# A change to a kernel

A Trainium2 kernel in raw Bass. Each change is traced through the code before it is run; then its result is given, and at the end why.

## The inputs

From the reference program:

~~~python
kernel_name = 'mk_sandwich_d2_jaxref_r8_7d4318'
~~~

The reference program's inputs, by name, type and shape:

~~~text
L0_attn_hidden_states: float32 [4, 256, 512]
L0_attn_W_in: float32 [2048, 512]
L0_attn_conv_w: float32 [1024, 4]
L0_attn_conv_b: float32 [1024]
L0_attn_W_x: float32 [64, 1024]
L0_attn_W_dt: float32 [1024, 32]
L0_attn_b_dt: float32 [1024]
L0_attn_A_log: float32 [1024, 16]
L0_attn_D: float32 [1024]
L0_attn_W_out: float32 [512, 1024]
L0_ffn_gate_w: int32 [1376, 512]
L0_ffn_gate_s: float32 [1376]
L0_ffn_up_w: int32 [1376, 512]
L0_ffn_up_s: float32 [1376]
L0_ffn_down_w: int32 [512, 1376]
L0_ffn_down_s: float32 [512]
L1_attn_Wq: float32 [4096, 512]
L1_attn_Wkr: float32 [512, 512]
L1_attn_Wdk: float32 [512, 512]
L1_attn_Wupk: float32 [512, 512]
L1_attn_Wupv: float32 [1024, 512]
L1_attn_Wo: float32 [512, 4096]
L1_ffn_w1: float32 [1792, 512]
L1_ffn_mean_w1: float32 [1792, 512]
L1_ffn_w2: float32 [512, 1792]
L1_ffn_mean_w2: float32 [512, 1792]
L1_ffn_w3: float32 [1792, 512]
L1_ffn_mean_w3: float32 [1792, 512]
~~~

## The kernel

This version passes the check below. Parts that the changes do not touch are left out, as marked.

~~~python
import numpy as np
import concourse.bass as bass
from concourse import mybir
F32 = mybir.dt.float32
F32R = mybir.dt.float32r
I32 = mybir.dt.int32
ALU = mybir.AluOpType
ACT = mybir.ActivationFunctionType
AX_X = mybir.AxisListType.X
P = 128
BATCH, SEQ, DM = 4, 256, 512
TOK = BATCH * SEQ
TT = TOK // P
KM = DM // P
HALF = 512
D_IN, N_ST, K_CONV, RANK = 1024, 16, 4, 32
KI = D_IN // P
NX = RANK + 2 * N_ST
# ... lines 19 to 21 left out
HEADS, GROUPS, HD = 32, 8, 128
HPG = HEADS // GROUPS
# ... lines 24 to 29 left out
C_ID, C_COS, C_SIN = 0, P, P + SEQ
C_COSK, C_SINK, C_MASK, C_END = P + 2 * SEQ, P + 3 * SEQ, P + 4 * SEQ, 2 * P + 4 * SEQ
V_CW = 0
V_CB = V_CW + KI * K_CONV
V_BDT = V_CB + KI
V_AL = V_BDT + KI
V_D = V_AL + BATCH * KI * N_ST
V_END = V_D + BATCH * KI
N_SUMS = 8
KB = 1024
# ... lines 40 to 48 left out
class Stretches:
    def __init__(self, nc, *stretches):
        self.places = [Places(nc, f"stretch{i}", a, b) for i, (a, b) in enumerate(stretches)]
# ... lines 52 to 66 left out
def at_least(eng, sem, value):
    if isinstance(value, int) and value <= 0:
        return
    eng.wait_ge(sem, value)
# ... lines 71 to 80 left out
def exists(i, n):
    return not isinstance(i, int) or 0 <= i < n
# ... lines 83 to 86 left out
def cols(i, width):
    return bass.ds(i * width, width)
# ... lines 89 to 107 left out
def finish_phase(nc, tag, M, place, K, hidden=None, gate=None, w_raw=None, acc=None,
                 out_scale=None, last_out=None, norm_only=False, ahead=(), x_loads=()):
    signals = Signals(nc)
    sem = lambda n: signals(f"{tag}_{n}")
# ... lines 112 to 130 left out
    ident = M.const[:, C_ID:C_ID + P]
    ps_y = [M.ps[:, i, :] for i in range(2)]
    ps_t = [M.ps[:, 2 + i, :] for i in range(2)]
    store = last_out is not None
    lag = 1 if norm_only else 2
    def y_of(t, s):
        if not proj:
            return acc[:, bass.ds(t, 1), :].rearrange("p a c -> p (a c)")
        return tmp[:, :] if out_scale is not None else ps_y[s]
    def x_of(t):
        return M.x[:, t, :]
    with nc.Block() as block:
        @block.sync
        def _(sp):
            for i, (_, dst, src) in enumerate(x_loads):
# ... lines 146 to 156 left out
        def _(pe):
            def transposes(t, s):
                at_least(pe, xn_ready, t + 1)
                at_least(pe, x_lo, t - 1)
                for c in range(KM):
                    mm = nc.tensor.transpose(ps_t[s][:, c * P:(c + 1) * P], xn[s][:, c * P:(c + 1) * P], ident)
                mm.then_inc(transposed, 1)
            def step(t, s):
                if proj and t < TT:
# ... lines 166 to 168 left out
                    for k in range(K):
                        if isinstance(t, int) and t == 0:
                            pe.wait_ge(split_w, k + 1)
                            pe.wait_ge(split_wl, k + 1)
                        nc.tensor.matmul(ps_y[s], hh[s][:, k, :], wh[:, k, :], start=(k == 0), stop=False)
                        nc.tensor.matmul(ps_y[s], hh[s][:, k, :], wl[:, k, :], start=False, stop=False)
                        mm = nc.tensor.matmul(ps_y[s], hl[s][:, k, :], wh[:, k, :], start=False, stop=(k == K - 1))
                    mm.then_inc(y_ready, 1)
# ... lines 177 to 204 left out
        def _(pool):
            def gating(t, s):
                if gate is not None and t < TT:
                    at_least(pool, h_lo, t - 1)
                    nc.gpsimd.tensor_tensor(hg[s][:, :, :], hidden(t, s), gate(t, s),
                                            ALU.mult).then_inc(gated, 1)
# ... lines 211 to 238 left out
        def _(dve):
            def x_norm(t, s):
                at_least(dve, x_rstd, t + 1)
                at_least(dve, transposed, t - 1)
                nc.vector.tensor_scalar(xn[s][:, :], x_of(t), small[:, s, 22:23], small[:, s, 25:26],
                                        ALU.subtract, ALU.mult).then_inc(xn_ready, 1)
# ... lines 245 to 248 left out
            def y_moments_of(t, s):
# ... lines 250 to 252 left out
                if out_scale is not None:
                    at_least(dve, x_new, t)
                    nc.vector.tensor_tensor(y, ps_y[s], out_scale[:, :], ALU.mult).then_inc(scaled, 1)
# ... lines 256 to 260 left out
                nc.vector.tensor_scalar(small[:, s, 8:9], small[:, s, 7:8], LN_EPS, None, ALU.add).then_inc(y_var, 1)
            def residual(t, s):
                at_least(dve, y_rstd, t + 1)
                at_least(dve, x_new, t)
                nc.vector.tensor_scalar(tmp[:, :], y_of(t, s), small[:, s, 6:7], small[:, s, 9:10],
                                        ALU.subtract, ALU.mult).then_inc(y_normed, 1)
                at_least(dve, y_normed, t + 1)
                nc.vector.tensor_tensor(x_of(t), x_of(t), tmp[:, :], ALU.add).then_inc(x_new, 1)
            def x_moments_of(t, s):
                if not norm_only:
                    at_least(dve, x_new, t + 1)
                for i, (first, _, _) in enumerate(x_loads):
# ... lines 273 to 279 left out
                nc.vector.tensor_scalar(small[:, s, 24:25], small[:, s, 23:24], LN_EPS, None, ALU.add).then_inc(x_var, 1)
# ... lines 281 to 303 left out
def widen_phase(nc, tag, M, place, F, kind, raw_dram, base_dram=None, hidden=None,
                x_conv=None, gate=None, scales=None, coeff=None, second=None, diff=None, raw=None, base=None, ahead=()):
    signals = Signals(nc)
    sem = lambda n: signals(f"{tag}_{n}")
# ... lines 308 to 328 left out
    ps = [[M.ps[:, 4 * s + 2 * a:4 * s + 2 * a + 2, :].rearrange("p a c -> p (a c)") for a in range(2)] for s in range(2)]
    with nc.Block() as block:
        @block.sync
        def _(sp):
            def step(f, s):
                at_least(sp, w_full if kind == "diff" else w_lo, f - 1)
                if not (isinstance(f, int) and f < 2):
# ... lines 336 to 338 left out
                if diff is not None and exists(f, N_SUMS):
                    at_least(sp, d_abs, f * 3 - 3)
                    for a, (w, m) in enumerate(diff["pairs"]):
# ... lines 342 to 351 left out
        def _(pe):
            def step(f, s):
# ... lines 354 to 357 left out
                for a in range(2):
                    for k in range(KM):
                        for w, x in ((wh, M.xh), (wh, M.xl), (wl, M.xh)):
                            for h in range(2):
                                mm = nc.tensor.matmul(ps[s][a][:, h * HALF:(h + 1) * HALF], w[s][:, a, k, :],
# ... lines 363 to 365 left out
                    mm.then_inc(prod, 1)
            paired_steps(pe, F, step)
        @block.scalar
        def _(act):
# ... lines 370 to 380 left out
            def differences(f, s):
                for a in range(3):
                    at_least(act, d_sub, 3 * f + a + 1)
                    nc.scalar.activation(dw[s][:, a, :], dw[s][:, a, :], ACT.Abs,
                                         accum_out=diff["sums"][:, a, bass.ds(f, 1)]).then_inc(d_abs, 1)
            def step(f, s):
# ... lines 387 to 390 left out
                if kind == "ssm":
                    at_least(act, prod, 2 * f + 1)
                    at_least(act, first_done, f - 1)
                    nc.scalar.activation(mid[s][:, :], ps[s][0], ACT.Identity, bias=M.vec[:, bass.ds(f + V_CB, 1)],
                                         scale=M.vec[:, bass.ds(f * K_CONV + V_CW + K_CONV - 1, 1)]).then_inc(tap, 1)
                    at_least(act, prod, 2 * f + 2)
                    nc.scalar.activation(gate[:, :, cols(f, SEQ)], by_batch(ps[s][1]),
# ... lines 398 to 401 left out
                else:
# ... lines 403 to 405 left out
                    sc = scales[0][:, bass.ds(f, 1)] if kind == "int" else 1.0
                    nc.scalar.activation(m[:, :], ps[s][0], ACT.Silu, scale=sc).then_inc(first_done, 1)
# ... lines 408 to 436 left out
        def _(dve):
# ... lines 438 to 440 left out
            def whole(f, s):
                at_least(dve, w_sign, f + 1)
                for a, lo, hi in ((0, 0, WC // 2), (1, WC // 2, WC), (2, WC, RC)):
                    src = full[s][:, lo:hi]
                    dst = second[0][:, bass.ds(f, 1), :].rearrange("p a c -> p (a c)") if a == 2 else src
                    ins = nc.vector.scalar_tensor_tensor(dst, src, coeff[:, a:a + 1], base[s][:, lo:hi], ALU.mult, ALU.add)
                ins.then_inc(w_full, 1)
            def step(f, s):
# ... lines 449 to 452 left out
                if kind == "ssm":
                    m = mid[s][:, :].rearrange("p (b t) -> p b t", b=BATCH)
                    src = ps[s][0].rearrange("p (b t) -> p b t", b=BATCH)
                    for j in range(1, K_CONV):
                        at_least(dve, tap, 4 * f + j)
                        nc.vector.scalar_tensor_tensor(m[:, :, j:SEQ], src[:, :, 0:SEQ - j],
                                                       M.vec[:, bass.ds(f * K_CONV + V_CW + K_CONV - 1 - j, 1)],
                                                       m[:, :, j:SEQ], ALU.mult, ALU.add).then_inc(tap, 1)
                else:
                    at_least(dve, prod, 2 * f + 2)
                    at_least(dve, first_done, f + 1)
                    sc = scales[1][:, bass.ds(f, 1)] if kind == "int" else 1.0
                    nc.vector.scalar_tensor_tensor(hidden[:, bass.ds(f, 1), :].rearrange("p a c -> p (a c)"), ps[s][1],
                                                   sc, mid[s % len(mid)][:, :], ALU.mult, ALU.mult).then_inc(second_done, 1)
# ... lines 467 to 474 left out
def ssm_parameters(nc, M, place, x_conv, dt, bc_dram, wx, wdt, block_mean, bm, cm):
    signals = Signals(nc)
    sem = lambda n: signals(f"par_{n}")
# ... lines 478 to 487 left out
    ps_x = M.ps[0:NX, 0:2, :].rearrange("p a c -> p (a c)")
    ps_m = M.ps[0:NX, 2:4, :].rearrange("p a c -> p (a c)")
    ps_dt = [M.ps[:, 4 + 2 * s:6 + 2 * s, :].rearrange("p a c -> p (a c)") for s in range(2)]
    with nc.Block() as block:
        @block.sync
        def _(sp):
            sp.wait_ge(normed, 2)
            for b in range(BATCH):
                sp.dma_start(bc_dram[b, :, :], ssm[RANK:NX, b * SEQ:(b + 1) * SEQ]).then_inc(stored, 16)
            sp.wait_ge(stored, 16 * BATCH)
            sp.dma_start(bm[:, :, :], bc_dram[0:1, 0:N_ST, :].broadcast_to((P, N_ST, SEQ))).then_inc(loaded, 16)
            sp.dma_start(cm[:, :, :], bc_dram[0:1, N_ST:2 * N_ST, :].broadcast_to((P, N_ST, SEQ))).then_inc(loaded, 16)
            sp.wait_ge(loaded, 32)
        @block.tensor
        def _(pe):
            def mean(h):
                pe.wait_ge(squared, h + 1)
                nc.tensor.matmul(ps_m[:, h * HALF:(h + 1) * HALF], block_mean[:, :],
                                 sq[:, h * HALF:(h + 1) * HALF], start=True, stop=True).then_inc(mean_ready, 1)
            for h in range(2):
                for k in range(KI):
                    mm = nc.tensor.matmul(ps_x[:, h * HALF:(h + 1) * HALF], wx[:, k, :],
                                          x_conv[:, 2 * h:2 * h + 2, k * SEQ:(k + 1) * SEQ],
                                          start=(k == 0), stop=(k == KI - 1))
                mm.then_inc(raw_ready, 1)
                if h == 1:
                    mean(0)
            mean(1)
            pe.wait_ge(pad_zero, 1)
            pe.wait_ge(normed, 2)
            for f in range(KI):
                at_least(pe, magnitude, f - 1)
                at_least(pe, positive, f - 1)
                for h in range(2):
                    mm = nc.tensor.matmul(ps_dt[f % 2][:, h * HALF:(h + 1) * HALF], wdt[:, f * P:(f + 1) * P],
                                          ssm[:, h * HALF:(h + 1) * HALF], start=True, stop=True)
                mm.then_inc(pre, 1)
        @block.scalar
        def _(act):
            nc.scalar.activation(M.vec[:, V_AL:V_D], M.vec[:, V_AL:V_D], ACT.Exp).then_inc(a_exp, 1)
            for h in range(2):
                act.wait_ge(raw_ready, h + 1)
                half = slice(h * HALF, (h + 1) * HALF)
                nc.scalar.activation(sq[:, half], ps_x[:, half], ACT.Square).then_inc(squared, 1)
                nc.scalar.activation(raw[:, half], ps_x[:, half], ACT.Copy).then_inc(kept, 1)
                act.wait_ge(eps_added, h + 1)
                nc.scalar.activation(sq[:, half], sq[:, half], ACT.Sqrt).then_inc(rooted, 1)
            for f in range(KI):
                act.wait_ge(pre, f + 1)
                nc.scalar.activation(log1p[:, f * TOK:(f + 1) * TOK], ps_dt[f % 2], ACT.Abs,
                                     bias=M.vec[:, V_BDT + f:V_BDT + f + 1]).then_inc(magnitude, 1)
                act.wait_ge(magnitude, f + 1)
                nc.scalar.activation(log1p[:, f * TOK:(f + 1) * TOK], log1p[:, f * TOK:(f + 1) * TOK],
                                     ACT.Exp, scale=-1.0).then_inc(exped, 1)
            for f in range(KI):
                act.wait_ge(exped, f + 1)
                nc.scalar.activation(log1p[:, f * TOK:(f + 1) * TOK], log1p[:, f * TOK:(f + 1) * TOK],
                                     ACT.Ln, bias=1.0).then_inc(logged, 1)
        @block.vector
        def _(dve):
            nc.vector.memset(ssm[NX:P, :], 0.0).then_inc(pad_zero, 1)
            dve.wait_ge(a_exp, 1)
            nc.vector.tensor_scalar(M.vec[:, V_AL:V_D], M.vec[:, V_AL:V_D], -1.0, None, ALU.mult).then_inc(a_done, 1)
            for h in range(2):
                half = slice(h * HALF, (h + 1) * HALF)
                dve.wait_ge(mean_ready, h + 1)
                nc.vector.tensor_scalar(sq[:, half], ps_m[:, half], RMS_EPS, None, ALU.add).then_inc(eps_added, 1)
                dve.wait_ge(rooted, h + 1)
                nc.vector.reciprocal(sq[:, half], sq[:, half]).then_inc(inverse, 1)
                dve.wait_ge(inverse, h + 1)
                dve.wait_ge(kept, h + 1)
                nc.vector.tensor_tensor(ssm[0:NX, half], raw[:, half], sq[:, half], ALU.mult).then_inc(normed, 1)
            for f in range(KI):
                dve.wait_ge(magnitude, f + 1)
                bias = M.vec[:, V_BDT + f:V_BDT + f + 1]
                nc.vector.tensor_scalar(dt[:, :, f * SEQ:(f + 1) * SEQ], by_batch(ps_dt[f % 2]), bias, 0.0,
                                        ALU.add, ALU.max).then_inc(positive, 1)
            for f in range(KI):
                dve.wait_ge(logged, f + 1)
                dve.wait_ge(positive, f + 1)
                part = dt[:, :, f * SEQ:(f + 1) * SEQ]
                nc.vector.tensor_tensor(part, part, by_batch(log1p[:, f * TOK:(f + 1) * TOK]), ALU.add).then_inc(dt_done, 1)
    signals.close()
# ... lines 571 to 593 stand in the diff
            body(0, j)
        with eng.Fori(1, BATCH) as b:
            with eng.Fori(0, KI // 2) as j:
                body(b, j)
    with nc.Block() as block:
        @block.sync
        def _(sp):
            def load(b):
                for h in range(2):
                    at_least(sp, inflow_in, b * 2 * KI - 1 + h)
# ... lines 604 to 610 stand in the diff
            with sp.Fori(1, BATCH) as b:
                load(b)
            sp.wait_ge(w_in, 16)
# ... lines 614 to 619 stand in the diff
                    at_least(pool, inflow_in, s * 2 - 2)
                    nc.gpsimd.tensor_tensor(u[r][:, :], flat_dt[:, cols(s, SEQ)], flat_x[:, cols(s, SEQ)],
                                            ALU.mult).then_inc(u_ready, 1)
                    pool.wait_ge(u_ready, s + 1)
                    for h in range(2):
                        at_least(pool, b_in[h], b * 16)
                        pool.wait_ge(slots_free, s * 2 + h + 1)
                        nc.gpsimd.tensor_tensor(slot[2 * r + h].rearrange("p (n t) -> p n t", n=NH),
# ... lines 628 to 634 stand in the diff
            def finish(s, r):
                nc.scalar.activation(flat_x[:, cols(s, SEQ)], ps_y[r], ACT.Copy).then_inc(finished, 1)
            def body(b, j):
                for r in range(2):
# ... lines 639 to 688 stand in the diff
                for r in range(2):
                    s = b * KI + j * 2 + r
# ... lines 691 to 703 stand in the diff
    signals = Signals(nc)
    sem = lambda n: signals(f"kv_{n}")
    R = ROPE_HALF
    NF, VC = 3 * KM, GROUPS * HD
    BUFS = 4
    kinds = ["latent"] * KM + ["rotated", "plain"] * KM
    items = [("step", f) for f in range(NF)]
    for k in range(KM):
        items.insert(6 + 3 * k, ("values", k))
    RING = 3
    raw_in, q_in = [sem(f"raw_in{i}") for i in range(RING)], sem("query_weights_in")
    q_hi, q_lo = sem("query_weights_hi"), sem("query_weights_lo")
    w_hi, w_lo, prod = sem("w_hi"), sem("w_lo"), sem("products")
    plain_act, plain_dve, v_kept = sem("plain_kept_act"), sem("plain_kept_dve"), sem("values_kept")
    c_hi, c_lo = sem("c_hi"), sem("c_lo")
    turned_done, sine_done, cosine_done, rotated = sem("turned"), sem("sine"), sem("cosine"), sem("rotated")
    rows, total, coeff_done = sem("diff_rows"), sem("diff_total"), sem("coeff_done")
    vwh, vwl = place("vwh", [P, KM, VC], F32R), place("vwl", [P, KM, VC], F32R)
    wh = [place(f"wh{i}", [P, KM * P], F32R) for i in range(RING)]
    wl = [place(f"wl{i}", [P, KM * P], F32R) for i in range(RING)]
    turned = [spare(f"turned{i}", [P, TOK]) for i in range(2)]
    direct = [spare(f"direct{i}", [P, TOK]) for i in range(2)]
    table = lambda c: M.const[:, c:c + SEQ].rearrange("p (b t) -> p b t", b=1).broadcast_to((P, BATCH, SEQ))
    ps = [M.ps[:, 2 * s:2 * s + 2, :].rearrange("p a c -> p (a c)") for s in range(BUFS)]
    item_of = {it: n for n, it in enumerate(items)}
    def weight(it):
        kind, i = items[it]
        if kind == "step":
            return raw[it % RING][:, 0:KM * P], wh[i % RING][:, :], wl[i % RING][:, :]
        return raw[it % RING][:, :], vwh[:, i, :], vwl[:, i, :]
    with nc.Block() as block:
        @block.sync
        def _(sp):
            for it, (kind, i) in enumerate(items):
                if it < RING:
                    continue
                sp.wait_ge(w_lo, it - RING + 1)
                src, dst = (w_kv[:, i * KM * P:(i + 1) * KM * P], raw[it % RING][:, 0:KM * P]) if kind == "step" else (w_v[:, i, :], raw[it % RING][:, :])
                sp.dma_start(dst, src).then_inc(raw_in[it % RING], 16)
            sp.wait_ge(w_lo, len(items))
            sp.wait_ge(prod, NF)
            sp.dma_start(wq_raw[:, :], wq[:, 0:KM * HPG * HD]).then_inc(q_in, 16)
            sp.wait_ge(q_in, 16)
        @block.tensor
        def _(pe):
            def psum_free(f):
                g = f - BUFS
                if g < 0:
                    if f == BUFS - 1:
                        pe.wait_ge(coeff_done, 1)
                    return
                if g >= NF:
                    pe.wait_ge(v_kept, g - NF + 1)
                elif kinds[g] == "latent":
                    pe.wait_ge(c_lo, g + 1)
                elif kinds[g] == "rotated":
                    pe.wait_ge(cosine_done, (g - KM) // 2 + 1)
                else:
                    pe.wait_ge(plain_act, (g - KM) // 2 + 1)
                    pe.wait_ge(plain_dve, (g - KM) // 2 + 1)
            pe.wait_ge(rows, 1)
            nc.tensor.matmul(M.ps[:, 7, 0:3], M.ones[:, :], M.row_sums[:, :], start=True, stop=True).then_inc(total, 1)
            for f in range(NF):
                it = item_of[("step", f)]
                pe.wait_ge(w_hi, it + 1)
                pe.wait_ge(w_lo, it + 1)
                psum_free(f)
                if kinds[f] == "plain":
                    pe.wait_ge(c_lo, KM)
                xh, xl = (ch, cl) if kinds[f] == "plain" else (M.xh, M.xl)
                for k in range(KM):
                    for w, x in ((wh, xh), (wh, xl), (wl, xh)):
                        for h in range(2):
                            mm = nc.tensor.matmul(ps[f % BUFS][:, h * HALF:(h + 1) * HALF], w[f % RING][:, k * P:(k + 1) * P],
                                                  x[:, k, h * HALF:(h + 1) * HALF],
                                                  start=(k == 0 and w is wh and x is xh), stop=(k == KM - 1 and w is wl))
                mm.then_inc(prod, 1)
            pe.wait_ge(w_lo, len(items))
            for t in range(TT):
                f = NF + t
                psum_free(f)
                for k in range(KM):
                    for c, w in ((ch, vwh), (ch, vwl), (cl, vwh)):
                        for h in range(2):
                            mm = nc.tensor.matmul(ps[f % BUFS][:, h * HALF:(h + 1) * HALF], c[:, k, t * P:(t + 1) * P],
                                                  w[:, k, h * HALF:(h + 1) * HALF],
                                                  start=(k == 0 and w is vwh and c is ch), stop=(k == KM - 1 and c is cl))
                mm.then_inc(prod, 1)
        @block.scalar
        def _(act):
# ... lines 794 to 800 left out
            def evacuate(f):
                act.wait_ge(prod, f + 1)
                src = ps[f % BUFS]
# ... lines 804 to 807 left out
                elif kinds[f] == "latent":
                    nc.scalar.activation(ch[:, f, :], src, ACT.Copy).then_inc(c_hi, 1)
                elif kinds[f] == "rotated":
# ... lines 811 to 829 left out
        def _(pool):
# ... lines 831 to 835 left out
            for f in range(NF):
# ... lines 837 to 839 left out
                if kinds[f] == "rotated":
                    j = (f - KM) // 2
                    pool.wait_ge(turned_done, 4 * j + 4)
                    nc.gpsimd.tensor_tensor(by_batch(turned[j % 2][:, :]), by_batch(turned[j % 2][:, :]), table(C_SINK),
                                            ALU.mult).then_inc(sine_done, 1)
# ... lines 845 to 848 left out
        def _(dve):
            def add_turned(j):
                dve.wait_ge(cosine_done, j + 1)
                dve.wait_ge(sine_done, j + 1)
                for q in range(4):
                    rows, to = slice(q * R, (q + 1) * R), (q % 2) * 2 * R
                    nc.vector.tensor_tensor(K[to:to + R, 2 * j + q // 2, :], direct[j % 2][rows, :], turned[j % 2][rows, :],
                                            ALU.add).then_inc(rotated, 1)
            nc.vector.tensor_reduce(M.row_sums[:, :], M.diff_sums[:, :, :], AX_X, ALU.add).then_inc(rows, 1)
            dve.wait_ge(total, 1)
            nc.vector.tensor_scalar(M.coeff[:, :], M.ps[:, 7, 0:3], 1.0 / N_DIFF, None, ALU.mult).then_inc(coeff_done, 1)
            for f in range(NF):
                src = ps[f % BUFS]
# ... lines 862 to 864 left out
                elif kinds[f] == "rotated":
# ... lines 866 to 868 left out
                    nc.vector.tensor_tensor(by_batch(direct[j % 2][:, :]), by_batch(src), table(C_COSK), ALU.mult).then_inc(cosine_done, 1)
# ... lines 870 to 877 left out
def attention_phase(nc, M, place, raw, wqh, wql, K, V, acc, wq, wo):
    signals = Signals(nc)
    sem = lambda n: signals(f"att_{n}")
    U = GROUPS * BATCH
    SCALE = float(HD) ** -0.5
# ... lines 883 to 899 left out
    ident = M.const[:, C_ID:C_ID + P]
    ps_q = M.ps[:, 0:2, :].rearrange("p a c -> p (a c)")
    s0 = M.ps[:, 2, :].rearrange("p (h k) -> p h k", h=HPG)
    s1 = M.ps[:, 3:5, :].rearrange("p a (h k) -> p (a h) k", k=SEQ)
    X = [M.ps[:, 5 + i, :] for i in range(3)]
# ... lines 905 to 915 left out
    def more(g, b):
        return not (isinstance(g, int) and g == GROUPS - 1 and b == BATCH - 1)
    def after(g, b):
        return (g, b + 1) if b < BATCH - 1 else (g + 1, 0)
    with nc.Block() as block:
        @block.sync
        def _(sp):
            def load(g):
                if not isinstance(g, int):
# ... lines 925 to 932 left out
        def _(pe):
            def queries(g, b):
# ... lines 935 to 940 left out
                for h in range(HPG):
                    for k in range(KM):
                        for w, x in ((wqh, M.xh), (wqh, M.xl), (wql, M.xh)):
                            mm = nc.tensor.matmul(ps_q[:, h * SEQ:(h + 1) * SEQ], w[:, k, h * HD:(h + 1) * HD],
                                                  x[:, k, b * SEQ:(b + 1) * SEQ],
                                                  start=(k == 0 and w is wqh and x is M.xh), stop=(k == KM - 1 and w is wql))
                mm.then_inc(q_prod, 1)
            def scores(g, b):
# ... lines 949 to 951 left out
                keys = K[:, bass.ds(g, 1), :].rearrange("p a t -> p (a t)")
                for h in range(HPG):
                    nc.tensor.matmul(s0[:, h, :], q[:, h, 0:P], keys[:, b * SEQ:b * SEQ + P], start=True, stop=True)
                for h in range(HPG):
                    mm = nc.tensor.matmul(s1[:, h, :], q[:, h, P:SEQ], keys[:, b * SEQ:(b + 1) * SEQ], start=True, stop=True)
                mm.then_inc(scored, 1)
            def output(g, b):
# ... lines 959 to 963 left out
                for t in range(QT):
                    for h in range(HPG):
                        part = slice(h * P, (h + 1) * P)
                        nc.tensor.matmul(X[t], oh[:, t, part], woh[:, h, :], start=(h == 0), stop=False)
                        nc.tensor.matmul(X[t], oh[:, t, part], wol[:, h, :], start=False, stop=False)
                        mm = nc.tensor.matmul(X[t], ol[:, t, part], woh[:, h, :], start=False, stop=(h == HPG - 1))
                    mm.then_inc(o_prod, 1)
            def attend(g, b):
                v = g * BATCH + b
                pe.wait_ge(normed, v + 1)
                for h in range(HPG):
                    mm = nc.tensor.transpose(X[2][:, h * P:(h + 1) * P], pa[:, h, :], ident)
                mm.then_inc(flipped, 1)
                for i in range(QT):
                    at_least(pe, added, v * 2 - 1 + i)
                    for h in range(HPG):
                        mm = nc.tensor.transpose(X[i][:, h * P:(h + 1) * P], pb[:, h, i * P:(i + 1) * P], ident)
                    mm.then_inc(flipped, 1)
# ... lines 982 to 988 left out
            def body(g, b):
# ... lines 990 to 993 left out
                elif not (isinstance(g, int) and g == 0):
# ... lines 995 to 1003 left out
        def _(act):
# ... lines 1005 to 1010 left out
            def exps(g, b):
# ... lines 1012 to 1015 left out
                for h in range(HPG):
                    nc.scalar.activation(pa[:, h, :], s0[:, h, :], ACT.Exp, bias=nm[:, h:h + 1], scale=SCALE,
                                         accum_out=sums[:, h:h + 1])
                for h in range(HPG):
                    ins = nc.scalar.activation(pb[:, h, :], s1[:, h, :], ACT.Exp, bias=nm[:, 4 + h:5 + h], scale=SCALE,
                                               accum_out=sums[:, 4 + h:5 + h])
                ins.then_inc(exped, 1)
# ... lines 1023 to 1030 left out
            def body(g, b):
# ... lines 1032 to 1034 left out
                if b == 2 and not (isinstance(g, int) and g == GROUPS - 1):
# ... lines 1036 to 1053 left out
        def _(pool):
            def sine(g, b):
                v = g * BATCH + b
                pool.wait_ge(q_turned, v + 1)
                nc.gpsimd.tensor_tensor(heads(turned[:, :]), heads(turned[:, :]), over_heads(C_SIN, SEQ), ALU.mult).then_inc(q_sine, 1)
# ... lines 1059 to 1064 left out
            def body(g, b):
                if more(g, b):
                    sine(*after(g, b))
                if b == 2 and not (isinstance(g, int) and g == GROUPS - 1):
# ... lines 1069 to 1074 left out
        def _(dve):
            def cosine(g, b):
                v = g * BATCH + b
                dve.wait_ge(q_turned, v + 1)
                nc.vector.tensor_tensor(heads(direct[:, :]), heads(ps_q), over_heads(C_COS, SEQ), ALU.mult).then_inc(q_cosine, 1)
            def rotate(g, b):
# ... lines 1081 to 1084 left out
                nc.vector.tensor_tensor(flat(q), direct[:, :], turned[:, :], ALU.add).then_inc(q_done, 1)
            def maxima(g, b):
                v = g * BATCH + b
                dve.wait_ge(scored, v + 1)
                nc.vector.tensor_tensor(s0, s0, over_heads(C_MASK, P), ALU.add).then_inc(masked, 1)
                nc.vector.tensor_tensor(s1[:, :, P:SEQ], s1[:, :, P:SEQ], over_heads(C_MASK, P), ALU.add).then_inc(masked, 1)
# ... lines 1091 to 1095 left out
                nc.vector.tensor_scalar(nm[:, :], mx[:, :], -SCALE, None, ALU.mult).then_inc(neg_max, 1)
            def probabilities(g, b):
# ... lines 1098 to 1102 left out
                for h in range(HPG):
                    nc.vector.tensor_scalar(pa[:, h, :], pa[:, h, :], inv[:, h:h + 1], None, ALU.mult)
                for h in range(HPG):
                    ins = nc.vector.tensor_scalar(pb[:, h, :], pb[:, h, :], inv[:, 4 + h:5 + h], None, ALU.mult)
                ins.then_inc(normed, 1)
            def accumulate(v, b):
                for t in range(QT):
                    dve.wait_ge(o_prod, v * QT + t + 1)
                    nc.vector.tensor_tensor(acc[:, QT * b + t, :], X[t], acc[:, QT * b + t, :], ALU.add).then_inc(added, 1)
            def body(g, b):
# ... lines 1113 to 1117 left out
                if not (isinstance(v, int) and v == 0):
# ... lines 1119 to 1138 left out
def program(nc, D, out, stop_after=None, taps=None):
    M = type("Memory", (), {})()
    M.ps = nc.alloc_psum_tensor("psum", [P, 8, HALF], F32)
# ... lines 1142 to 1144 left out
    M.const = resident("const", [P, C_END])
    M.ones = resident("ones", [P, P])
    M.half = resident("half", [P, 1])
    M.diff_sums = resident("diff_sums", [P, 3, N_SUMS])
    M.row_sums = resident("row_sums", [P, 3])
    M.coeff = resident("coeff", [P, 3])
    z = resident.at
    at = lambda tag, kb: Places(nc, tag, z + kb * KB, end)
    M.x = at("tok", 0)("x", [P, TT, DM])
    opnd = at("opnd", 16)
    M.xh, M.xl = opnd("xh", [P, KM, TOK], F32R), opnd("xl", [P, KM, TOK], F32R)
    M.scratch32 = at("scratch", 16)("s", [P, 8 * TOK])
    mamba = at("ssm", 48)
    x_conv = mamba("x_conv", [P, BATCH, KI * SEQ])
    gate = mamba("gate", [P, BATCH, KI * SEQ])
    dt = mamba("dt", [P, BATCH, KI * SEQ])
    M.vec = mamba("vec", [P, V_END])
    free = (mamba.at - z + KB - 1) // KB
    par = at("par", free)
    wx, wdt, block_mean = par("wx", [P, KI, NX]), par("wdt", [P, D_IN]), par("block_mean", [NX, NX])
    ssm_in = at("in", free + 8)
    in_raw = [ssm_in(f"raw{i}", [P, 2 * KM * P]) for i in range(2)]
    w_res = at("w_out", free)("w", [P, KI, DM])
    scan_places = at("scan", free + 19)
    bm, cm = scan_places("bm", [P, N_ST, SEQ]), scan_places("cm", [P, N_ST, SEQ])
# ... lines 1170 to 1181 left out
    def step_weights(buffers, dram, width):
        return [(b[:, 0:width], dram[:, i * width:(i + 1) * width]) for i, b in enumerate(buffers)]
# ... lines 1184 to 1186 left out
    finish_phase(nc, "n0", M, at("n0", free), 0, norm_only=True,
                 x_loads=[(t, M.x[:, t:u, :], tokens[:, t:u, :]) for t, u in ((1, 2), (2, 4), (4, TT))],
                 ahead=step_weights(in_raw, D["w_in"], 2 * KM * P) + [(M.vec[:, :], D["vec"]), (M.const[:, P:], D["const"][:, P:])])
    if stop_after == "n0": return M
    widen_phase(nc, "in", M, ssm_in, KI, "ssm", D["w_in"], x_conv=x_conv, gate=gate, raw=in_raw,
                ahead=[(wx[:, :, :], D["w_x"]), (wdt[:, :], D["w_dt"]), (block_mean[:, :], D["block_mean"])])
    M.x_conv, M.gate, M.dt = x_conv, gate, dt
    if stop_after == "in": return M
    ssm_parameters(nc, M, par, x_conv, dt, D["bc"], wx, wdt, block_mean, bm, cm)
    if stop_after == "par": return M
    scan_phase(nc, M, scan_places, x_conv, dt, D["bc"], bm, cm, w_res, D["w_out"])
    if stop_after == "scan": return M
    tile_of = lambda a: (lambda t, s: a[:, t // QT, :].rearrange("p (d c) -> p d c", d=KI)[:, :, s * P:(s + 1) * P])
    finish_phase(nc, "fa", M, Stretches(nc, (z + 112 * KB, z + free * KB), (z + (free + 16) * KB, z + top * KB), (gu.at, end)), KI,
# ... lines 1201 to 1217 left out
    K, V = att("k", [P, GROUPS, TOK]), att("v", [P, TT, GROUPS * HD])
    M.K, M.V, M.ch = K, V, ch
# ... lines 1220 to 1225 left out
    M.acc = acc
# ... lines 1227 to 1232 left out
    M.hidden, M.down = hidden1, down1
    if stop_after == "md": return M
    last = Stretches(nc, (z + 16 * KB, z + 48 * KB), (z + 132 * KB, end))
    finish_phase(nc, "fd", M, last, F1, hidden=plain(hidden1), w_raw=down1, last_out=out)
    return M
def shape_constants():
# ... lines 1239 to 1250 left out
    for lo, hi in ((0, RANK), (RANK, RANK + N_ST), (RANK + N_ST, NX)):
# ... lines 1252 to 1261 left out
def lay_out(a):
    flat = lambda w: np.ascontiguousarray(w.reshape(P, -1))
    per_channel = lambda v: v.reshape(KI, P, -1).transpose(1, 0, 2).reshape(P, -1)
    c, m = shape_constants()
    L = {"x": a["L0_attn_hidden_states"].reshape(TOK, DM), "const": c, "block_mean": m}
    L["vec"] = np.ascontiguousarray(np.concatenate(
# ... lines 1268 to 1293 left out
def kernel(**inputs):
# ... lines 1295 to 1299 left out
    D["bc"] = nc.dram_tensor("bc_rows", (BATCH, 2 * N_ST, SEQ), F32).ap()
# ... lines 1301 to 1304 left out
~~~

## The check

Each version is built for the chip and then run in the instruction-level simulator with its race detector on. The run must end, and the outputs must be finite and agree with the reference within bounds. A version can fail by a data race, a semaphore race, a deadlock, NaN or inf, wrong values, a read of memory that it has not written, or a refusal by the build. The simulator fills memory that was never written with NaN and refuses most reads of bytes that still belong to an earlier tile. The race detector takes semaphore waits and drains, with what follows from them, as order. Queue order serves between TensorE's matmuls and transposes, except in the row-tile case below; on another engine it does not order a compute instruction's write after an earlier compute instruction's read, whatever the distance. It also counts as data races, when nothing orders them, two engines on one PSUM bank and 32-partition quadrant, reads included; two matmuls from different row tiles of one tiling mode into one bank and quadrant; and two Pool instructions in which different Q7 cores both read or both write the same 16 partitions, the cores being counted from each operand's start partition. A wait on an engine's compute instruction covers its earlier compute instructions. Most reads of SBUF or PSUM bytes last written under another tensor's name are refused, padding included.

## Change 1, to the kernel above

~~~diff
--- before.py
+++ after.py
@@ -571,23 +571,27 @@
 def scan_phase(nc, M, place, x_conv, dt, bc_dram, bm, cm, w_next, w_next_dram):
     signals = Signals(nc)
     sem = lambda n: signals(f"scan_{n}")
-    NH, PIECES = N_ST // 2, 8
-    NP = N_ST // PIECES
-    W = NH * SEQ
-    SLOTS = 4
+    NH, CHUNKS = N_ST // 2, 4
+    NC = N_ST // CHUNKS
+    W, CW = NH * SEQ, NC * SEQ
+    SLOTS, SHARED = 4, 0
+    OWN = CHUNKS - 1
     w_in = sem("next_weight_in")
     b_in, c_in = [sem("b_in0"), sem("b_in1")], [sem("c_in0"), sem("c_in1")]
     heads_zero, inflow_in, decayed, u_ready = sem("heads_zero"), sem("inflow"), sem("decayed"), sem("u_ready")
-    scanned, weighted, slots_free, finished, skip_ready = sem("scanned"), sem("weighted"), sem("slots_free"), sem("finished"), sem("skip_ready")
+    scanned, weighted, weighted_pool = sem("scanned"), sem("weighted"), sem("weighted_pool")
+    slots_free, finished, skip_ready = sem("slots_free"), sem("finished"), sem("skip_ready")
     u, xd = ([place(f"{n}{i}", [P, SEQ]) for i in range(2)] for n in ("u", "xd"))
     slot = [M.scratch32[:, i * W:(i + 1) * W] for i in range(SLOTS)]
-    decay = [M.ps[:, 2 + i, :] for i in range(2)]
-    by_state = lambda ap: ap.rearrange("p (n t) -> p n t", n=NP)
-    state = [M.ps[:, 4 + i, :] for i in range(4)]
+    decay = [M.ps[:, 1 + 2 * i:3 + 2 * i, :].rearrange("p a c -> p (a c)") for i in range(2)]
+    by_state = lambda ap: ap.rearrange("p (n t) -> p n t", n=NC)
+    state = M.ps[:, 5:7, :].rearrange("p a c -> p (a c)")
     ident = M.const[:, C_ID:C_ID + P]
-    ps_y = [M.ps[:, i, 0:SEQ] for i in range(2)]
+    ps_y = [M.ps[:, 7 * i, 0:SEQ] for i in range(2)]
     flat_x = x_conv[:, :, :].rearrange("p b c -> p (b c)")
     flat_dt = dt[:, :, :].rearrange("p b c -> p (b c)")
+    part = lambda r, c: slot[2 * r + c // 2][:, (c % 2) * CW:(c % 2 + 1) * CW]
+    weights = lambda c: cm[:, c * NC:(c + 1) * NC, :].rearrange("p n t -> p (n t)")
     def pairs(eng, body):
         body(0, 0)
         with eng.Fori(1, KI // 2) as j:
@@ -604,7 +608,9 @@
                     sp.dma_start(bm[:, h * NH:(h + 1) * NH, :],
                                  bc_dram[bass.ds(b, 1), h * NH:(h + 1) * NH, :].broadcast_to((P, NH, SEQ))).then_inc(b_in[h], 16)
                 for h in range(2):
-                    at_least(sp, weighted, b * PIECES * KI - 4 + 4 * h)
+                    at_least(sp, weighted, b * KI * OWN - 2 + 2 * h)
+                    if h == SHARED // 2:
+                        at_least(sp, weighted_pool, b * KI)
                     sp.dma_start(cm[:, h * NH:(h + 1) * NH, :],
                                  bc_dram[bass.ds(b, 1), N_ST + h * NH:N_ST + (h + 1) * NH, :].broadcast_to((P, NH, SEQ))).then_inc(c_in[h], 16)
             sp.dma_start(w_next[:, :, :], w_next_dram).then_inc(w_in, 16)
@@ -614,6 +620,9 @@
         @block.gpsimd
         def _(pool):
             pool.sem_inc(slots_free, SLOTS)
+            def weigh(s, r):
+                pool.wait_ge(scanned, s * CHUNKS + SHARED + 1)
+                nc.gpsimd.tensor_tensor(part(r, SHARED), part(r, SHARED), weights(SHARED), ALU.mult).then_inc(weighted_pool, 1)
             def body(b, j):
                 for r in range(2):
                     s = b * KI + j * 2 + r
@@ -628,7 +637,13 @@
                                                 bm[:, h * NH:(h + 1) * NH, :],
                                                 u[r][:, :].rearrange("p (a t) -> p a t", a=1).broadcast_to((P, NH, SEQ)),
                                                 ALU.mult).then_inc(inflow_in, 1)
+                        if h == 0 and r > 0:
+                            at_least(pool, c_in[SHARED // 2], b * 16)
+                            weigh(s - 1, 0)
+                        elif h == 0 and not (isinstance(s, int) and s == 0):
+                            weigh(s - 1, 1)
             pairs(pool, body)
+            weigh(BATCH * KI - 1, 1)
         @block.scalar
         def _(act):
             act.wait_ge(heads_zero, 2)
@@ -639,50 +654,44 @@
                     s = b * KI + j * 2 + r
                     nc.scalar.activation(xd[r][:, :], flat_x[:, cols(s, SEQ)], ACT.Identity,
                                          scale=M.vec[:, bass.ds(s + V_D, 1)]).then_inc(skip_ready, 1)
-                    for c in range(PIECES):
-                        last = c == 4 and not (isinstance(s, int) and s == 0)
-                        if last:
+                    for c in range(CHUNKS):
+                        ends = c == CHUNKS - 1 and not (isinstance(s, int) and s == 0)
+                        if ends:
                             act.wait_ge(slots_free, s * 2 + SLOTS)
-                        at_least(act, scanned, s * PIECES + c - 1)
-                        for n in range(NP):
+                        at_least(act, scanned, s * CHUNKS + c - 1)
+                        for n in range(NC):
                             ins = nc.scalar.activation(by_state(decay[c % 2])[:, n, 1:SEQ], flat_dt[:, bass.ds(s * SEQ + 1, SEQ - 1)], ACT.Exp,
-                                                       scale=M.vec[:, bass.ds(s * N_ST + V_AL + c * NP + n, 1)])
+                                                       scale=M.vec[:, bass.ds(s * N_ST + V_AL + c * NC + n, 1)])
                         ins.then_inc(decayed, 1)
-                        if last:
+                        if ends:
                             finish(s - 1, 1 - r)
             pairs(act, body)
             act.wait_ge(slots_free, BATCH * KI * 2 + SLOTS)
             finish(BATCH * KI - 1, 1)
         @block.vector
         def _(dve):
-            def part(r, c):
-                return slot[2 * r + c // 4][:, (c % 4) * NP * SEQ:(c % 4 + 1) * NP * SEQ]
-            def weigh(b, s, r, c):
-                dve.wait_ge(scanned, s * PIECES + c + 1)
-                if c % 4 == 0:
-                    at_least(dve, c_in[c // 4], b * 16)
-                nc.vector.tensor_tensor(part(r, c), state[c % 4], cm[:, c * NP:(c + 1) * NP, :].rearrange("p n t -> p (n t)"),
-                                        ALU.mult).then_inc(weighted, 1)
             def body(b, j):
                 for r in range(2):
                     s = b * KI + j * 2 + r
-                    for c in range(PIECES):
-                        dve.wait_ge(decayed, s * PIECES + c + 1)
-                        if c % 4 == 0:
-                            dve.wait_ge(inflow_in, s * 2 + c // 4 + 1)
-                        at_least(dve, weighted, s * PIECES + c - 3)
-                        nc.vector.tensor_tensor_scan(state[c % 4], decay[c % 2], part(r, c), 0.0, ALU.mult, ALU.add).then_inc(scanned, 1)
-                        if c > 0:
-                            weigh(b, s, r, c - 1)
-                        elif r > 0:
-                            weigh(b, s - 1, 1 - r, PIECES - 1)
-                        elif not (isinstance(s, int) and s == 0):
-                            weigh(None, s - 1, 1 - r, PIECES - 1)
+                    own = 0
+                    for c in range(CHUNKS):
+                        dve.wait_ge(decayed, s * CHUNKS + c + 1)
+                        if c % 2 == 0:
+                            dve.wait_ge(inflow_in, s * 2 + c // 2 + 1)
+                        if c == SHARED:
+                            nc.vector.tensor_tensor_scan(part(r, c), decay[c % 2], part(r, c), 0.0, ALU.mult, ALU.add).then_inc(scanned, 1)
+                            continue
+                        at_least(dve, weighted, s * OWN + own)
+                        nc.vector.tensor_tensor_scan(state, decay[c % 2], part(r, c), 0.0, ALU.mult, ALU.add).then_inc(scanned, 1)
+                        dve.wait_ge(scanned, s * CHUNKS + c + 1)
+                        if own in (0, 1):
+                            at_least(dve, c_in[c // 2], b * 16)
+                        nc.vector.tensor_tensor(part(r, c), state, weights(c), ALU.mult).then_inc(weighted, 1)
+                        own += 1
             for d in decay:
                 nc.vector.memset(by_state(d)[:, :, 0:1], 0.0).then_inc(heads_zero, 1)
             dve.wait_ge(heads_zero, 2)
             pairs(dve, body)
-            weigh(None, BATCH * KI - 1, 1, PIECES - 1)
         @block.tensor
         def _(pe):
             def body(b, j):
@@ -691,13 +700,16 @@
                     at_least(pe, finished, s - 1)
                     pe.wait_ge(skip_ready, s + 1)
                     nc.tensor.matmul(ps_y[r], ident, xd[r][:, :], start=True, stop=False)
-                    for h in range(2):
-                        for n in range(NH):
-                            if n % NP == 0:
-                                pe.wait_ge(weighted, s * PIECES + 4 * h + n // NP + 1)
-                            mm = nc.tensor.matmul(ps_y[r], ident, slot[2 * r + h][:, n * SEQ:(n + 1) * SEQ],
-                                                  start=False, stop=(h == 1 and n == NH - 1))
-                        mm.then_inc(slots_free, 1)
+                    for i, c in enumerate((1, 0, 2, 3)):
+                        if c == SHARED:
+                            pe.wait_ge(weighted_pool, s + 1)
+                        else:
+                            pe.wait_ge(weighted, s * OWN + c)
+                        for n in range(NC):
+                            mm = nc.tensor.matmul(ps_y[r], ident, part(r, c)[:, n * SEQ:(n + 1) * SEQ],
+                                                  start=False, stop=(i == CHUNKS - 1 and n == NC - 1))
+                        if i % 2:
+                            mm.then_inc(slots_free, 1)
             pairs(pe, body)
     signals.close()
 def key_value_phase(nc, M, place, spare, raw, K, V, ch, cl, w_kv, w_v, wq_raw, wqh, wql, wq):
~~~

### Trace

1. The diff, in order.
- Constants: 8 pieces become `CHUNKS = 4`, `NC = 4`, `CW = 1024`; `SHARED = 0`, `OWN = 3`; new semaphore `weighted_pool`.
- PSUM: `decay` becomes banks 1-2 and 3-4, `state` banks 5-6, `ps_y` banks 0 and 7. `part` and `weights` become lambdas over `slot` and `cm`.
- Sync: the `cm` reload waits on `weighted` with new counts, and on `weighted_pool` for half 0.
- Pool: new `weigh(s, r)` multiplies chunk 0 in place, one step late, plus one after the loops.
- Scalar: four chunks, `finish` moved to c == 3.
- Vector: chunk 0 scanned into `part`, chunks 1 to 3 into `state` and weighed at once; the deferred `weigh` is gone.
- Tensor: chunk order (1, 0, 2, 3), with `slots_free` after i = 1 and i = 3.

2. Shapes and banks. `CW` is 4 * 256 = 1024 fp32, 4096 bytes, two banks. `M.ps[:, 1 + 2 * i:3 + 2 * i, :]` gives {1,2} and {3,4}; `5:7` gives {5,6}; `7 * i` gives 0 and 7. All eight banks are used once. Each slot is 2048 wide, so `part(r, c)` takes slot 2r + c//2 at columns 0 or 1024; four slots fill the 8192 columns of `scratch32`. The Exp writes n*256+1 to n*256+255, inside one bank, and matmul outputs are 256 columns in one bank.

3. Operand legality. Could a vector instruction have two PSUM inputs, which the Trainium skill says reads the second as zeros? The scan reads `decay` (PSUM) and `part` (SBUF); the weighing reads `state` (PSUM) and `cm` (SBUF). One each. The Pool operands in `weigh` are `part` and `cm`, both SBUF, so the rule that GpSimd cannot reach PSUM holds. All tiles start at partition 0, so each Q7 core stays on its own partitions.

4. Decay contents. Column 0 of each state is zeroed by `memset(by_state(d)[:, :, 0:1], 0.0)` on both buffers; scalar and vector both wait `heads_zero` 2. Columns 1 to 255 come from the Exp. The scan over 1024 therefore restarts at every state, and nothing unwritten is read.

5. Decay ring. Scalar waits `scanned >= s*4 + c - 1` before writing buffer c%2. At s=0, c=2 the value is 1: chunk 0's scan, the previous reader of buffer 0. At s=1, c=0 it is 3: chunk 2 of step 0, also buffer 0. At s=31, c=3 it is 126, covering chunk index 125 (s=31, c=1), the same buffer. Vector waits `decayed` s*4+c+1. While vector reads banks 1-2, scalar can only write 3-4, and the reverse, so no bank conflict.

6. State. Is `state`, now single, overwritten while read? Before each scan: `at_least(dve, weighted, s * OWN + own)`. At s=0: 0, 1, 2; at s=1, own=0: 3, which is step 0's chunk 3. After the scan, `dve.wait_ge(scanned, s * CHUNKS + c + 1)` orders the read; chunk 0 also increments `scanned`, so c=1 gives s*4+2, correct. Only vector touches banks 5-6.

7. Chunk 0 handoff. The scan writes `part(r, 0)` in place after `inflow_in` s*2+1, with the same pattern in and out. Pool waits `scanned >= s*4 + 1`, exactly that scan. Tensor waits `weighted_pool >= s+1`. Indices: at s=1, r=1 Pool runs `weigh(0, 0)`; at s=2, r=0 `weigh(1, 1)`; s=0 is skipped by the `elif`; after the loops `weigh(31, 1)`. That makes 32 increments, with slot parity correct.

8. Slot reuse. Pool waits `slots_free >= s*2+h+1`, starting at 4. At s=2, h=0 that is 5: tensor's first increment at step 0, after chunks 1 and 0, which make up slot 0. h=1 needs 6, after chunks 2 and 3. Tensor's waits on `weighted` are s*3+c: 1, 2, 3 at s=0, matching own order. The Trainium skill states that matmuls complete in program order, so the increment on the last one covers its chunks. Pool's own earlier write in `weigh` is covered because tensor waited on `weighted_pool`.

9. Reload of `cm`. Half 0 holds chunks 0 and 1, half 1 chunks 2 and 3. For b=1, half 0 waits `weighted >= 24-2 = 22`, which is step 7's chunk 1 (7*3+1), and `weighted_pool >= 8`, which is `weigh(7, 1)`. Half 1 waits 24, step 7's chunk 3. Does anyone read new `cm` too early? Vector waits `c_in[0]` at c=1 and `c_in[1]` at c=2. Pool waits `c_in[0]` at r=1 before `weigh(8, 0)`; `weigh(7, 1)` at s=8 deliberately reads the old table, and the reload waits for it. Each next increment of `c_in` follows waits that vector and Pool passed, so no wait can be met by a later load.

10. Deadlock at the boundary. Pool at s=8 waits `b_in[0] >= 16`; sync issued that load after `inflow_in` 15, then half 1 after 16, both before its `cm` waits. Pool then writes inflow(8,0), runs `weigh(7, 1)`, which needs `scanned` 29, and lets the `cm` load go. Inflow(8,0) needs `slots_free` 17, step 6's first half, which needs `weighted_pool` 7, done in Pool's step 7. Vector's chunk 1 at s=8 waits for the `cm` load, which now proceeds. No cycle.

11. Deadlock in the steady state. Scalar at step s, c=3 waits `slots_free >= 2s+4`, all of step s-1. Tensor there needs `weighted_pool` s, issued in Pool's step s between the two inflows, which needs only `scanned` (s-1)*4+1 and tensor's step s-2 first half. Tensor also needs `weighted` 3s, whose decays scalar issued in step s-1. Tensor's `finished >= s-1` needs `finish(s-2)`, done in scalar's step s-1. At the end, Pool's `weigh(31, 1)` leads to `slots_free` 68, and the last `finish` follows.

12. `ps_y` and `xd`. Tensor writes bank 0 or 7 after `finished` s-1; scalar reads the other bank in `finish(s-1)`. Rewriting `xd[r]` at s=2 follows scalar's wait for `slots_free` 6 in step 1, after step 0's matmuls. `flat_x` of step s-1 is overwritten after the chain from `u_ready` through inflow and tensor. `u[r]` keeps its `inflow_in` s*2-2 wait.

13. Weighing. Values are the same sums in another order, in fp32. The riskiest new access is Pool's read of `cm` half 0 one step late across the batch boundary; `at_least(sp, weighted_pool, b * KI)` closes it against the reload, and `scanned` closes its read of `part`. No fault was found, so the forecast is a clean run.

Verdict before the run: it passes the check (chance of passing: 88 in 100).

### Result

The version passed the check. It also gave the right result on a Trainium2 chip.

## Why change 1 passed

A near version failed with a data race:

~~~text
PsumBankConflict: PSUM bank conflict (core 0): Activation READ(psum) and the earlier PE WRITE(psum) both use PSUM bank 0, partitions 0-31, and nothing orders them: the earlier instruction is PE instruction #472 and engine Activation is only synchronized with PE instructions through #467.
Prior Instruction I-2417 :  PE Matmult out=[dt.float32@psum_set+256:[[4096, 128], [1, 256]]] in=[dt.float32@scratch_s_58_set+5888:[[8192, 128], [1, 256]], dt.float32@res_const_49_set:[[1280, 128], [1, 128]]] start_tensor_calc=False stop_tensor_calc=False tile_size=(128, 128) tile_position=(0, 0) 
[cut]
~~~

From that version to this one:

~~~diff
--- before.py
+++ after.py
@@ -588,5 +588,5 @@
     state = M.ps[:, 5:7, :].rearrange("p a c -> p (a c)")
     ident = M.const[:, C_ID:C_ID + P]
-    ps_y = [M.ps[:, 0, i * SEQ:(i + 1) * SEQ] for i in range(2)]
+    ps_y = [M.ps[:, 7 * i, 0:SEQ] for i in range(2)]
     flat_x = x_conv[:, :, :].rearrange("p b c -> p (b c)")
     flat_dt = dt[:, :, :].rearrange("p b c -> p (b c)")
@@ -656,4 +656,7 @@
                                          scale=M.vec[:, bass.ds(s + V_D, 1)]).then_inc(skip_ready, 1)
                     for c in range(CHUNKS):
+                        ends = c == CHUNKS - 1 and not (isinstance(s, int) and s == 0)
+                        if ends:
+                            act.wait_ge(slots_free, s * 2 + SLOTS)
                         at_least(act, scanned, s * CHUNKS + c - 1)
                         for n in range(NC):
@@ -661,6 +664,5 @@
                                                        scale=M.vec[:, bass.ds(s * N_ST + V_AL + c * NC + n, 1)])
                         ins.then_inc(decayed, 1)
-                        if c == CHUNKS - 1 and not (isinstance(s, int) and s == 0):
-                            act.wait_ge(slots_free, s * 2 + SLOTS)
+                        if ends:
                             finish(s - 1, 1 - r)
             pairs(act, body)
~~~

The place that broke in the near version is `ps_y`. Tensor opens step s after `at_least(pe, finished, s - 1)`, which covers `finish` through step s-2, and after `skip_ready` s+1, which scalar raises before `finish(s - 1, 1 - r)`, so it may write `ps_y[r]` while scalar is still copying the other buffer in `finish(s - 1, 1 - r)`. No semaphore orders that pair, so different banks must keep them apart. `ps_y = [M.ps[:, 7 * i, 0:SEQ] for i in range(2)]` does this with banks 0 and 7; `decay` and `state` take banks 1 to 6.

The near version put both buffers in bank 0, at columns 0 and 256. Its message names a PE write at `psum_set+256`, which is `ps_y[1]`, reading `scratch` at 5888 = 5120 + 3 * 256, the fourth matmul of chunk 1 with r = 1. Activation was synchronized through #467. The five instructions to #472 fit the identity matmul and those four. The reader is likely `finish` of the previous step on `ps_y[0]`.

The deciding rule stands in the message and the stated check: one PSUM bank and partition quadrant, two engines, nothing ordering them. The PSUM page adds that disjoint columns of one bank collide on trn2. In both versions `act.wait_ge(slots_free, s * 2 + SLOTS)` precedes `finish`, so moving it does not separate these two accesses.

The trace in hindsight. Step 12 decided it: tensor writes bank 0 or 7 while "scalar reads the other bank", resting on the bank count in step 2. Step 13 ranked the late `cm` read as riskiest; the near run failed at `ps_y`, though step 12 had closed that.

Step 11 is false in "which needs only `scanned` (s-1)*4+1 and tensor's step s-2 first half": Pool also waits on `b_in`, on `u_ready`, on `inflow_in` s*2-2 and, for r = 1, on `c_in[0]`. Steps 9 and 10 treat the table loads at the batch boundary.

The pass settles the deadlock doubts of steps 10 and 11 for the simulated run. The chip gave the right result in a run of its own.

To carry over. When a change repacks PSUM so that a double buffer moves, check that its halves stay in different banks wherever one engine may write one half while another reads the other with no semaphore between them.
